# A change to a kernel

A Trainium2 kernel in raw Bass. Each change is traced through the code before it is run; then its result is given, and at the end why.

## The inputs

From the reference program:

~~~python
kernel_name = 'mk_flamingo_gated_d2_seqx_r4_b6da94'
~~~

The reference program's inputs, by name, type and shape:

~~~text
x: float32 [4, 512, 512]
ctx_2048: float32 [4, 512, 512]
mask_BxSxS2_ff0: float32 [4, 512, 512]
g_xattn: float32 [2]
g_ffn: float32 [2]
L0_ffn_w_r: float32 [512]
L0_ffn_b_r: float32 []
L0_ffn_w1: float32 [512, 2048]
L0_ffn_b1: float32 [2048]
L0_ffn_w2: float32 [2048, 512]
L0_ffn_b2: float32 [512]
L1_xattn_wq: float32 [512, 512]
L1_xattn_bq: float32 [512]
L1_xattn_wk: float32 [512, 512]
L1_xattn_bk: float32 [512]
L1_xattn_wv: float32 [512, 512]
L1_xattn_bv: float32 [512]
L1_xattn_wo: float32 [512, 512]
L1_xattn_bo: float32 [512]
L1_ffn_W1: float32 [2048, 512]
L1_ffn_W2: float32 [512, 2048]
~~~

## The kernel

This version passes the check below. Parts that the changes do not touch are left out, as marked.

~~~python
from contextlib import ExitStack
import concourse.bass as bass
from concourse import mybir
F32 = mybir.dt.float32
BF16 = mybir.dt.bfloat16
I32 = mybir.dt.int32
I16 = mybir.dt.int16
F32R = mybir.dt.float32r
FP8 = mybir.dt.float8e4
ALU = mybir.AluOpType
ACT = mybir.ActivationFunctionType
AX = mybir.AxisListType
P = 128
LN_EPS = 1e-5
W8_EPS = 1e-8
BIT_EPS = 1e-5
QMAX = 127.0
ROUND = 1.5 * 2.0 ** 23
# ... lines 19 to 23 left out
def rows(ap, b):
    return tiles(ap[b])
def tiles(ap):
    return ap.rearrange("(t p) c -> p t c", p=P)
class Link:
    def __init__(self, eng, semaphore, per, b):
        self.eng, self.sem, self.per, self.b, self.count = eng, semaphore, per, b, 0
    def wait(self):
        self.eng.wait_ge(self.sem, self.b * self.per + self.count)
    def __call__(self, ins):
        ins.then_inc(self.sem, 1)
        self.count += 1
        self.wait()
def layer_norm_stats(dve, link, src, stats):
    for t in range(src.shape[1]):
        dve.bn_stats(stats[:, t, :], src[:, t, :]).then_inc(link.sem, 1)
        link.count += 1
# ... lines 41 to 51 left out
    for _ in range(NEWTON_STEPS):
# ... lines 53 to 65 left out
):
    with ExitStack() as ctx:
        sh = Shared()
        C = x.shape[2]
        def sb(name, shape, dt=F32):
            return ctx.enter_context(nc.sbuf_tensor(name, shape, dt))
        sh.ident = sb("ident", [P, P])
        sh.ident_b = sb("ident_b", [P, P], BF16)
        sh.ones = sb("ones", [P, P])
        sh.gates = sb("gates", [P, 4])
        sh.w_amax = sb("w_amax", [P, 2, C // P])
        sh.w_scale = sb("w_scale", [P, 2, C // P])
        sh.w_inv = sb("w_inv", [P, 2, C // P])
        sh.psum = [ctx.enter_context(nc.psum_tensor(f"psum{i}", [P, 512], F32)) for i in range(8)]
        sh.psum_b = [t[:, :].bitcast(BF16) for t in sh.psum]
        sh.psum_i = [t[:, :].bitcast(I16) for t in sh.psum]
        sh.x_mid = [nc.dram_tensor(f"x_mid{b}_dram", (x.shape[1], C), F32, kind="Internal").ap() for b in range(x.shape[0])]
        DF = w1.shape[1]
        sh.bw1T = sb("bw1T", [P, C // P, DF], FP8)
# ... lines 85 to 90 stand in the diff
        layer1(nc, sh, ctx_in, mask, bq, bk, bv, bo, out)
def layer0(nc, sh, x, ctx_in, g_xattn, g_ffn, w_r, b_r, w1, b1, w2, b2, wq, wk, wv, wo, bw1, bw2):
    B, S, C = x.shape
    DF = w1.shape[1]
    T = S // P
    CT_ = C // P
    FT = DF // P
    PAIRS = FT // 2
    KEEP = S // 2
    JT = KEEP // P
    SIG_SCALE = float(S) ** -0.5
    assert B == CT_
    ident, ident_b, ones, gates, psum, psum_b = sh.ident, sh.ident_b, sh.ones, sh.gates, sh.psum, sh.psum_b
    gate_x0, gate_f0 = gates[:, 0:1], gates[:, 2:3]
    with ExitStack() as ctx:
        def sb(name, shape, dt=F32):
            return ctx.enter_context(nc.sbuf_tensor(name, shape, dt))
# ... lines 108 to 110 left out
        def at(name, shape, dt, offset):
            return nc.alloc_sbuf_tensor_at(name, shape, dt, offset=offset)
        def sem(name):
# ... lines 114 to 119 stand in the diff
        xnr_ff = at("xnr_ff", [P, T, XW], F32, xn_at)
        parts_at = region("parts_at", 16 * K + 128)
        xn_hi = at("xn_hi", [P, T, C], F32R, parts_at)
        xn_lo = at("xn_lo", [P, T, C], F32R, parts_at + 8 * K)
        w_in = [at(f"w_in{i}", [P, CT_, C], F32, sh.front + 8 * K * i) for i in range(4)]
        w_whole = at("w_whole", [P, 2, CT_, C], BF16, sh.front + 40 * K)
        x_sel = [at("x_sel0", [P, JT, C], F32, parts_at + 12 * K + 128), at("x_sel1", [P, JT, C], F32, x_sel1_at)]
        w1_lo_at = region("w1_lo_at", 32 * K)
        w2_at = region("w2_at", 32 * K + 128)
        ctxT_at = region("ctxT_at", 16 * K)
        sig_at = region("sig_at", 16 * K)
# ... lines 131 to 133 left out
        b1_col = sb("b1_col", [P, FT])
        b2_row = sb("b2_row", [P, C])
# ... lines 136 to 142 stand in the diff
        rstd = sb("rstd", [P, T])
        nr_a = sb("nr_a", [P, T])
        nr_b = sb("nr_b", [P, T])
        stats_r = sb("stats_r", [P, T, 6])
        mv_r = sb("mv_r", [P, T, 2])
        rstd_r = sb("rstd_r", [P, T])
        c_in = at("c_in", [P, T, C], F32, w2_at)
        c_hi = at("c_hi", [P, T, C], F32R, w2_at + 8 * K)
        c_lo = at("c_lo", [P, T, C], F32R, w2_at + 16 * K)
        xnr_first = at("xnr_first", [P, T, XW], F32, w2_at + 24 * K)
# ... lines 153 to 159 left out
        BWC = FT * C // 4
        bw_raw = at("bw_raw", [P, BWC], F32, sig_at + 8 * K)
# ... lines 162 to 164 left out
        bw_inv = sb("bw_inv", [P, 2])
        round_cols = sb("round_cols", [P, 2])
# ... lines 167 to 174 stand in the diff
        rank_i = sb("rank_i", [P, T], I32)
        token_i = sb("token_i", [P, T], I32)
# ... lines 177 to 179 left out
        sel_dram = [nc.dram_tensor(f"sel_dram{b}", (KEEP, XW), F32, kind="Internal").ap() for b in range(B)]
# ... lines 181 to 187 left out
        bw_inv_ready = sem("bw_inv_ready")
# ... lines 189 to 192 left out
        round_ready = sem("round_ready")
# ... lines 194 to 200 stand in the diff
        chain_b = sem("chain_b")
# ... lines 202 to 207 left out
        c_lo_ready = sem("c_lo_ready")
        ctxT_psum = sem("ctxT_psum")
        ctxT_hi_ready = sem("ctxT_hi_ready")
        ctxT_lo_ready = sem("ctxT_lo_ready")
        sig_psum = sem("sig_psum")
# ... lines 213 to 215 left out
        xattn_psum = sem("xattn_psum")
        x1_ready = sem("x1_ready")
# ... lines 218 to 221 left out
        xn_sel_stored = sem("xn_sel_stored")
        xn_sel_loaded = sem("xn_sel_loaded")
        xsel_psum = sem("xsel_psum")
        xsel_hi_ready = sem("xsel_hi_ready")
        xsel_lo_ready = sem("xsel_lo_ready")
        ids_ready = sem("ids_ready")
        x_sel_loaded = sem("x_sel_loaded")
        x_sel_ready = sem("x_sel_ready")
        b2_ready = sem("b2_ready")
        h_psum = sem("h_psum")
        h_ready = sem("h_ready")
        osel_psum = sem("osel_psum")
        x2_ready = sem("x2_ready")
# ... lines 235 to 241 stand in the diff
        CHAIN_B = LN_LINKS + 3 * T + 1
        FIRST_TURN = 11
        def chunk(i, k):
            if i == 0:
                return (bw_raw[:, :].rearrange("p (t c) -> p t c", t=FT // 4),
                        bw1[BWC // C * P * k:BWC // C * P * (k + 1), :].rearrange("(t p) c -> p t c", p=P))
            return bw_raw[:, :], bw2[P * k:P * (k + 1), :]
        def bwT_half(i, n):
            k, half = divmod(n, 2)
# ... lines 251 to 253 left out
        def xnr(b):
            return xnr_first if b == 0 else xnr_ff
        def sel_bank(i):
            return psum[(2, 3)[i]] if i < 2 else psum[(5, 6)[i % 2]]
        with nc.Block() as block:
            @block.gpsimd
            def _(pool):
# ... lines 261 to 272 left out
                def select(b):
                    for t in range(T):
                        pool.wait_ge(index_ready, b * T + t + 1)
# ... lines 276 to 311 stand in the diff
            @block.sync
            def _(sp):
                sp.dma_start(xres[:, 0, :, :], rows(x, 0)).then_inc(x_loaded, 16)
                sp.dma_start(c_in[:, :, :], rows(ctx_in, 0)).then_inc(c_loaded, 16)
                def next_inputs(b):
                    if b == B - 2:
                        sp.wait_ge(xnr_ready, T)
                        sp.wait_ge(x1_stored, 16)
                    sp.wait_ge(xn_lo_ready, b * T + T)
                    sp.dma_start(xres[:, (b + 1) % 3, :, :], rows(x, b + 1)).then_inc(x_loaded, 16)
                    sp.wait_ge(ctxT_psum, b * CT_ + CT_)
                    sp.wait_ge(c_lo_ready, b * T + T)
                    sp.dma_start(c_in[:, :, :], rows(ctx_in, b + 1)).then_inc(c_loaded, 16)
                def store_x1(b):
# ... lines 326 to 365 stand in the diff
                act.dma_start(gates[:, 2:4], g_ffn.partition_broadcast(P)).then_inc(gates_loaded, 16)
# ... lines 367 to 376 left out
                def sigmoid(b, n):
                    act.wait_ge(sig_psum, b * CT_ + n + 1)
                    act.activation(sig[:, n, :], psum[n][:, :], ACT.Sigmoid, scale=SIG_SCALE).then_inc(sig_ready, 1)
                    act.wait_ge(sig_ready, b * CT_ + n + 1)
                    act.copy(sig_hi[:, n, :], sig[:, n, :]).then_inc(sig_hi_ready, 1)
                def spread_scores(b, bank):
                    act.wait_ge(score_psum, b + 1)
                    act.copy(score_row[min(b, 1)][:, :], bank[:, :]).then_inc(score_row_ready, 1)
# ... lines 385 to 408 left out
                def selected_highs(b):
                    for i in range(2):
                        act.wait_ge(xsel_psum, 2 * b + i + 1)
                        act.copy(xselT_hi[b % 2][:, 2 * i:2 * i + 2, :], sel_bank(2 * b + i)[:, :]).then_inc(xsel_hi_ready, 1)
# ... lines 413 to 441 left out
                def weights(slot):
                    if slot == 0:
                        act.wait_ge(round_ready, 2)
                        load_chunk(0)
                    if 1 <= slot <= 8:
                        magnitude(slot - 1)
                    m, second = divmod(slot - FIRST_TURN, 2)
                    if 0 <= m < 8:
                        if second:
                            whole_chunk(m)
                        else:
                            if m:
                                turned_chunk(m - 1, 0)
                            round_chunk(m)
                    if 1 <= m <= 8:
                        if second:
# ... lines 458 to 488 stand in the diff
                    (l_hi, l_lo), (r_hi, r_lo) = left, right
                    pe.matmul(dst, l_hi, r_hi, start=start, stop=False)
                    pe.matmul(dst, l_hi, r_lo, start=False, stop=False)
                    return pe.matmul(dst, l_lo, r_hi, start=False, stop=stop)
                def cross_attend(b, more):
                    if b == B - 1:
                        pe.wait_ge(score_row_ready, 1)
                    for n in range(CT_):
                        for t in range(T):
                            if n == 0:
                                pe.wait_ge(xn_lo_ready, b * T + t + 1)
                                pe.wait_ge(c_lo_ready, b * T + t + 1)
                            mm = three(psum[n][:, :], [p[:, t, n * P:(n + 1) * P] for p in (xn_hi, xn_lo)],
                                       [p[:, t, :] for p in (c_hi, c_lo)], t == 0, t == T - 1)
                        mm.then_inc(sig_psum, 1)
                        if n == 0:
                            pe.wait_ge(x1_ready, b * T + 1)
# ... lines 506 to 520 left out
                def spread_scores(b, bank):
                    pe.wait_ge(score_ready, b + 1)
                    if b >= 1:
                        pe.wait_ge(x1_ready, B * T + 1)
                    for t in range(T):
                        mm = pe.transpose(bank[:, t * P:(t + 1) * P], score_b[:, t:t + 1].to_broadcast([P, P]), ident[:, :])
                    mm.then_inc(score_psum, 1)
                def turn_selected(b):
                    pe.wait_ge(xn_sel_loaded, 16 * (b + 1))
                    for i in range(2):
                        for c in range(2):
                            for j in range(JT):
                                mm = pe.transpose(sel_bank(2 * b + i)[:, KEEP * c + P * j:KEEP * c + P * (j + 1)],
                                                  xn_sel[:, j, (2 * i + c) * P:(2 * i + c + 1) * P], ident[:, :])
                        mm.then_inc(xsel_psum, 1)
                pe.wait_ge(pool_const, 8)
# ... lines 537 to 568 stand in the diff
                def turn_chunk(m, half):
# ... lines 570 to 579 left out
                def weights(slot):
                    if slot in (9, 11):
                        bw_sums((slot - 9) // 2)
                    m, half = divmod(slot - FIRST_TURN - 2, 2)
# ... lines 584 to 605 stand in the diff
                    layer_norm_stats(dve, link, xres[:, b % 3, :, :], stats)
                def normed(link, b):
# ... lines 608 to 611 left out
                    dve.tensor_scalar(neg_mean[:, :], mv[:, :, 0], -1.0, None, ALU.mult).then_inc(mean_ready, 1)
                    layer_norm_power(dve, link, mv, var, rstd, nr_a, nr_b)
                    dve.memset(primer[:, 1:2], 0.0).then_inc(rstd_ready, 1)
                def centred_lows(b):
                    for t in range(T):
                        dve.wait_ge(xn_hi_ready, b * T + t + 1)
                        dve.scalar_tensor_tensor(xn_lo[:, t, :], xres[:, b % 3, t, :], neg_mean[:, t:t + 1],
                                                 xn_hi[:, t, :].bitcast(F32), ALU.add, ALU.subtract).then_inc(xn_lo_ready, 1)
                def context_lows(b):
                    for t in range(T):
                        dve.wait_ge(c_hi_ready, b * T + t + 1)
                        dve.scalar_tensor_tensor(c_lo[:, t, :], c_in[:, t, :], rstd[:, t:t + 1],
                                                 c_hi[:, t, :].bitcast(F32), ALU.mult, ALU.subtract).then_inc(c_lo_ready, 1)
                def w1_lows(pairs):
                    dve.wait_ge(w1_hi_ready, CT_)
                    for pair in pairs:
                        cols = slice(2 * P * pair, 2 * P * (pair + 1))
                        dve.tensor_tensor(w1_lo[:, :, cols], w1_raw[:, :, cols], w1_hi[:, :, cols].bitcast(F32),
                                          ALU.subtract).then_inc(w1_lo_ready, 1)
                def sig_low(b, n):
                    dve.wait_ge(sig_hi_ready, b * CT_ + n + 1)
                    dve.tensor_tensor(sig_lo[:, n, :], sig[:, n, :], sig_hi[:, n, :].bitcast(F32),
                                      ALU.subtract).then_inc(sig_lo_ready, 1)
                def residual(b):
                    for t in range(T):
                        dve.wait_ge(xattn_psum, b * T + t + 1)
# ... lines 638 to 644 stand in the diff
                        dve.wait_ge(pool_const, 9)
                    else:
                        dve.wait_ge(xn_sel_stored, 16 * T * b)
                    dve.tensor_scalar(xnr(b)[:, :, C:XW], token[:, :].unsqueeze(2).broadcast_to([P, T, XW - C]), 0.0, None,
# ... lines 649 to 655 stand in the diff
                        dve.wait_ge(xnr_ready, b * T + t + 1)
# ... lines 657 to 666 stand in the diff
                                                      ALU.is_gt, ALU.add, accum_out=rank[:, t:t + 1]))
                        dve.tensor_copy(rank_i[:, t:t + 1], rank[:, t:t + 1]).then_inc(index_ready, 1)
                def cross_attend(b, more):
                    if more:
                        link = Link(dve, chain_a, CHAIN_A, b + 1)
                        dve.wait_ge(x_loaded, b * 16 + 32)
                        token_stats(link, b + 1)
                    if b == 1:
                        dve.wait_ge(x1_ready, T + 1)
                        route_stats(first, 0)
                    sig_low(b, 0)
                    for c in range(CT_):
                        dve.wait_ge(ctxT_hi_ready, b * CT_ + c + 1)
                        dve.tensor_tensor(ctxT_lo[:, c, :], psum[4 + c][:, :], ctxT_hi[:, c, :].bitcast(F32),
                                          ALU.subtract).then_inc(ctxT_lo_ready, 1)
# ... lines 682 to 693 left out
                    if b == 1:
                        route_norm(first, 0)
                        dve.wait_ge(consts_loaded, 64)
                        scores(first, 0)
                    if more:
                        residual(b)
                def selected_lows(b):
                    for i in range(2):
                        dve.wait_ge(xsel_hi_ready, 2 * b + i + 1)
# ... lines 703 to 726 stand in the diff
                    link(dve.tensor_reduce(bw_sum[:, i:i + 1], psum[5 + i][:, 0:4], AX.X, ALU.add))
# ... lines 728 to 753 stand in the diff
                link = Link(dve, chain_a, CHAIN_A, 0)
                first = Link(dve, chain_b, CHAIN_B, 0)
# ... lines 756 to 761 left out
                for b in range(B - 1):
                    cross_attend(b, True)
                    if b == 0:
                        dve.wait_ge(consts_loaded, 64)
                        dve.tensor_scalar(b2_row[:, :], b2_row[:, :], gate_f0, None, ALU.mult).then_inc(b2_ready, 1)
                cross_attend(B - 1, False)
# ... lines 768 to 777 stand in the diff
    T = S // P
    CT_ = C // P
    FT = DF // P
# ... lines 781 to 787 left out
    ident, ident_b, ones, psum, psum_b, psum_i = sh.ident, sh.ident_b, sh.ones, sh.psum, sh.psum_b, sh.psum_i
    gate_x1, gate_f1 = sh.gates[:, 1:2], sh.gates[:, 3:4]
    with ExitStack() as ctx:
        def sb(name, shape, dt=F32):
            return ctx.enter_context(nc.sbuf_tensor(name, shape, dt))
# ... lines 793 to 795 left out
        def at(name, shape, dt, offset):
            return nc.alloc_sbuf_tensor_at(name, shape, dt, offset=offset)
        def sem(name):
            return ctx.enter_context(nc.semaphore(name))
        K = 1024
        q4_at = region("q4_at", 32 * K)
# ... lines 802 to 824 left out
        xres = at("xres2", [P, T, C], F32, xres_at)
# ... lines 826 to 873 left out
        xnq = at("xnq", [P, T, C], F32, q4_at)
        qxqT = at("qxqT", [P, CT_, S], BF16, q4_at + 12 * K)
        hact = at("hact", [P, 3, DF], F32, arena)
# ... lines 877 to 883 stand in the diff
        bq_ready = sem("bq_ready")
        chain1 = sem("chain1")
        linear_psum = sem("linear_psum")
        linear_act_ready = sem("linear_act_ready")
        linear_dve_ready = sem("linear_dve_ready")
# ... lines 889 to 892 left out
        ctxT_psum = sem("ctxT_psum2")
# ... lines 894 to 930 left out
        h_psum = sem("h_psum2")
        h_ready = sem("h_ready2")
# ... lines 933 to 959 left out
        LN_LINKS = 2 * T + 3 + 3 * NEWTON_STEPS
# ... lines 961 to 966 left out
        with nc.Block() as block:
            @block.gpsimd
            def _(pool):
# ... lines 970 to 983 left out
            def _(sp):
# ... lines 985 to 1050 left out
            def _(act):
# ... lines 1052 to 1173 left out
            def _(pe):
                for i in range(2):
                    for c in range(CT_):
                        for t in range(CT_):
# ... lines 1178 to 1184 stand in the diff
                            mm = pe.transpose(psum[4 * i + c][:, t * P:(t + 1) * P], w[:, t, c * P:(c + 1) * P], ident[:, :])
                        mm.then_inc(linear_psum, 1)
                pe.wait_ge(linear_act_ready, CT_ + 1)
                for t in range(CT_):
                    mm = pe.transpose(psum[0][:, t * P:(t + 1) * P], sh.w_scale[:, 1, t:t + 1].to_broadcast([P, P]), ident[:, :])
# ... lines 1190 to 1197 left out
                def context(b, c_in):
                    pe.wait_ge(c_loaded, b * 16 + 16)
                    for c in range(CT_):
# ... lines 1201 to 1203 left out
                        mm.then_inc(ctxT_psum, 1)
# ... lines 1205 to 1294 left out
                def up(b, t, more=False):
                    for f in range(FQ):
                        if more and f == 2:
                            pe.wait_ge(q_scaled, (b + 2) * CT_)
                        if t >= 1:
                            pe.wait_ge(h_ready, (b * T + t - 1) * FQ + f + 1)
                        hold(psum[2 + f])
                        for c in range(CT_):
                            mm = pe.matmul(psum[2 + f][:, :], qxT[:, c, t * P:(t + 1) * P],
                                           bw1T[:, c, 512 * f:512 * f + 512], start=(c == 0), stop=(c == CT_ - 1))
                        mm.then_inc(h_psum, 1)
# ... lines 1306 to 1325 left out
                def down(b, t):
                    hold(psum[6 + t % 2])
                    for f in range(FT):
                        mm = pe.matmul(psum[6 + t % 2][:, :], hqT[:, t % 2, f, :], bw2T[:, f, :],
                                       start=(f == 0), stop=(f == FT - 1))
                    mm.then_inc(down_psum, 1)
# ... lines 1332 to 1397 left out
            def _(dve):
# ... lines 1399 to 1515 left out
                def hidden_scales(b, t, link):
                    if t == 0:
                        for f in range(FQ):
                            dve.wait_ge(h_ready, b * T * FQ + f + 1)
                            dve.tensor_reduce(h_part[:, f:f + 1], hact[:, 0, 512 * f:512 * f + 512], AX.X, ALU.max,
                                              apply_absolute_value=True).then_inc(link.sem, 1)
# ... lines 1522 to 1644 left out
    x_mid = nc.dram_tensor("x_mid_dram", shape, _mybir.dt.float32, kind="Internal").ap()
# ... lines 1646 to 1649 left out
~~~

## The check

Each version is built for the chip and then run in the instruction-level simulator with its race detector on. The run must end, and the outputs must be finite and agree with the reference within bounds. A version can fail by a data race, a semaphore race, a deadlock, NaN or inf, wrong values, a read of memory that it has not written, or a refusal by the build. The simulator fills memory that was never written with NaN and refuses most reads of bytes that still belong to an earlier tile.

## Change 1, to the kernel above

~~~diff
--- before.py
+++ after.py
@@ -85,6 +85,8 @@
         sh.bw2T = sb("bw2T", [P, DF // P, C], FP8)
         sh.bw_mean = sb("bw_mean", [P, 2])
         sh.ids = sb("ids", [P, x.shape[0], 2], I32)
+        sh.wk_loaded = ctx.enter_context(nc.semaphore("wk_loaded"))
+        sh.wv_loaded = ctx.enter_context(nc.semaphore("wv_loaded"))
         sh.x2_stored = [ctx.enter_context(nc.semaphore(f"x2_stored_{b}")) for b in range(x.shape[0])]
         sh.front = nc.sbuf_base
         layer0(nc, sh, x, ctx_in, g_xattn, g_ffn, w_r, b_r, w1, b1, w2, b2, wq, wk, wv, wo, bw1, bw2)
@@ -114,6 +116,8 @@
             return ctx.enter_context(nc.semaphore(name))
         K = 1024
         XW = C + 8
+        RING = 3
+        ORDER = [0] + [B - 1] + list(range(1, B - 1))
         xres = sb("xres", [P, 3, T, C])
         xn_at = region("xn_at", 8 * K + 128)
         x_sel1_at = region("x_sel1_at", 4 * K)
@@ -136,7 +140,9 @@
         w1_hi = sb("w1_hi", [P, CT_, DF], F32R)
         w1_raw = at("w1_raw", [P, CT_, DF], F32, w1_lo_at)
         w1_lo = at("w1_lo", [P, CT_, DF], F32R, w1_lo_at)
-        w2_sb = at("w2_sb", [P, FT, C], F32, w2_at)
+        w2_hi = at("w2_hi", [P, FT, C], F32R, w2_at)
+        w2_raw = at("w2_raw", [P, 2 * RING, C], F32, sh.front + 8 * K)
+        w2_lo = at("w2_lo", [P, 2 * RING, C], F32R, sh.front + 8 * K)
         stats = sb("stats", [P, T, 6])
         mv = sb("mv", [P, T, 2])
         var = sb("var", [P, T])
@@ -167,8 +173,10 @@
         xselT_hi = [at(f"xselT_hi{i}", [P, CT_, KEEP], F32R, (parts_at, ctxT_at)[i]) for i in range(2)]
         xselT_lo = [at(f"xselT_lo{i}", [P, CT_, KEEP], F32R, (parts_at, ctxT_at)[i] + 4 * K) for i in range(2)]
         xn_sel = at("xn_sel", [P, JT, XW], F32, parts_at + 8 * K)
-        RING = 8
-        hT = at("hT", [P, RING, KEEP], F32, sig_at)
+        h_at = (sig_at, sig_at + 4 * K, sh.front + 20 * K)
+        h_hi = [at(f"h_hi{i}", [P, 2, KEEP], F32R, h_at[i]) for i in range(RING)]
+        h_raw = [at(f"h_raw{i}", [P, 2, KEEP], F32, h_at[i] + 2 * K) for i in range(RING)]
+        h_lo = [at(f"h_lo{i}", [P, 2, KEEP], F32R, h_at[i] + 2 * K) for i in range(RING)]
         score = sb("score", [P, T])
         score_b = sb("score_b", [P, T])
         rank = sb("rank", [P, T])
@@ -194,7 +202,13 @@
         w1_loaded = sem("w1_loaded")
         w1_hi_ready = sem("w1_hi_ready")
         w1_lo_ready = sem("w1_lo_ready")
-        w2_loaded = [sem(f"w2_loaded_{i}") for i in range(4)]
+        w2_loaded = [sem(f"w2_loaded_{i}") for i in range(RING)]
+        w2_hi_ready = sem("w2_hi_ready")
+        w2_lo_ready = sem("w2_lo_ready")
+        w2_used = sem("w2_used")
+        h_hi_ready = sem("h_hi_ready")
+        h_lo_ready = sem("h_lo_ready")
+        x1_loaded = sem("x1_loaded")
         x_loaded = sem("x_loaded")
         c_loaded = sem("c_loaded")
         chain_a = sem("chain_a")
@@ -235,7 +249,8 @@
         x1_stored = sem("x1_stored")
         xnr_ready = sem("xnr_ready")
         x2_stored = sh.x2_stored
-        w_loaded = [sem(f"w_loaded_{n}") for n in ("wv", "wq", "wo", "wk")]
+        wq_loaded = sem("wq_loaded")
+        wo_loaded = sem("wo_loaded")
         chain_w = sem("chain_w")
         LN_LINKS = 2 * T + 3 + 3 * NEWTON_STEPS
         CHAIN_A = LN_LINKS
@@ -276,36 +291,48 @@
                         pool.indirect_dma_start(
                             sel_dram[b][:, :], bass.IndirectOffsetOnAxis(ap=rank_i[:, t:t + 1], axis=0),
                             xnr(b)[:, t, :], None, bounds_check=KEEP - 1, oob_is_err=False).then_inc(xn_sel_stored, 16)
-                def fetch(b):
-                    pool.wait_ge(xn_sel_loaded, 16 * (b + 1))
-                    pool.tensor_copy(sh.ids[:, b, :], xn_sel[:, :, C]).then_inc(ids_ready, 1)
-                    pool.wait_ge(ids_ready, b + 1)
+                def load_selected(k):
+                    pool.wait_ge(xn_sel_stored, 16 * T * (k + 1))
+                    if k >= 1:
+                        pool.wait_ge(xsel_psum, 2 * k)
+                        pool.wait_ge(ids_ready, k)
+                    else:
+                        pool.wait_ge(sig_psum, B * CT_)
+                    pool.dma_start(xn_sel[:, :, :], sel_dram[k].rearrange("(j p) c -> p j c", p=P)).then_inc(xn_sel_loaded, 16)
+                def fetch(k):
+                    b = ORDER[k]
+                    pool.wait_ge(xn_sel_loaded, 16 * (k + 1))
+                    pool.tensor_copy(sh.ids[:, k, :], xn_sel[:, :, C]).then_inc(ids_ready, 1)
+                    pool.wait_ge(ids_ready, k + 1)
                     pool.wait_ge(x1_stored, 16 * (b + 1))
-                    if b >= 2:
-                        pool.wait_ge(x2_stored[b - 2], 16 * JT)
+                    if k >= 2:
+                        pool.wait_ge(x2_stored[ORDER[k - 2]], 16 * JT)
                     for j in range(JT):
                         pool.indirect_dma_start(
-                            x_sel[b % 2][:, j, :], None, sh.x_mid[b][:, :],
-                            bass.IndirectOffsetOnAxis(ap=sh.ids[:, b, j:j + 1], axis=0)).then_inc(x_sel_loaded, 16)
-                    pool.wait_ge(x_sel_loaded, 16 * JT * (b + 1))
-                    if b == 0:
+                            x_sel[k % 2][:, j, :], None, sh.x_mid[b][:, :],
+                            bass.IndirectOffsetOnAxis(ap=sh.ids[:, k, j:j + 1], axis=0)).then_inc(x_sel_loaded, 16)
+                    pool.wait_ge(x_sel_loaded, 16 * JT * (k + 1))
+                    if k == 0:
                         pool.wait_ge(b2_ready, 1)
-                    pool.tensor_tensor(x_sel[b % 2][:, :, :], x_sel[b % 2][:, :, :],
+                    pool.tensor_tensor(x_sel[k % 2][:, :, :], x_sel[k % 2][:, :, :],
                                        b2_row[:, :].unsqueeze(1).broadcast_to([P, JT, C]), ALU.add).then_inc(x_sel_ready, 1)
-                def put_back(b):
+                def put_back(k):
+                    b = ORDER[k]
                     for j in range(JT):
-                        pool.wait_ge(x2_ready, b * JT + j + 1)
+                        pool.wait_ge(x2_ready, k * JT + j + 1)
                         pool.indirect_dma_start(
-                            sh.x_mid[b][:, :], bass.IndirectOffsetOnAxis(ap=sh.ids[:, b, j:j + 1], axis=0),
-                            x_sel[b % 2][:, j, :], None).then_inc(x2_stored[b], 16)
+                            sh.x_mid[b][:, :], bass.IndirectOffsetOnAxis(ap=sh.ids[:, k, j:j + 1], axis=0),
+                            x_sel[k % 2][:, j, :], None).then_inc(x2_stored[b], 16)
                 for k in range(CT_):
                     pool.wait_ge(c_loaded, 16 * (k + 1))
                     pool.dma_start(w1_raw[:, k, :], w1[k * P:(k + 1) * P, :]).then_inc(w1_loaded, 16)
                     pool.wait_ge(w1_loaded, 16 * (k + 1))
                 select(0)
+                load_selected(0)
                 fetch(0)
                 for b in range(1, B):
                     select(b)
+                    load_selected(b)
                     fetch(b)
                     put_back(b - 1)
                 put_back(B - 1)
@@ -326,40 +353,46 @@
                     sp.wait_ge(x1_ready, b * T + T + 1)
                     sp.dma_start(tiles(sh.x_mid[b]), xres[:, b % 3, :, :]).then_inc(x1_stored, 16)
                     sp.wait_ge(x1_stored, 16 * (b + 1))
-                def load_selected(b):
-                    sp.wait_ge(xn_sel_stored, 16 * T * (b + 1))
-                    if b >= 1:
-                        sp.wait_ge(xsel_psum, 2 * b)
-                        sp.wait_ge(ids_ready, b)
-                    else:
-                        sp.wait_ge(sig_psum, B * CT_)
-                    sp.dma_start(xn_sel[:, :, :], sel_dram[b].rearrange("(j p) c -> p j c", p=P)).then_inc(xn_sel_loaded, 16)
-                def load_weight(n, b):
-                    sp.wait_ge(xn_sel_stored, 16 * T * (b + 1))
-                    w = (wv, wq, wo, wk)[n]
-                    sp.dma_start(w_in[n][:, :, :], w.rearrange("(t p) c -> p t c", p=P)).then_inc(w_loaded[n], 16)
+                def load_w2(g):
+                    k, p = divmod(g, PAIRS)
+                    if g >= RING:
+                        k0, p0 = divmod(g - RING, PAIRS)
+                        if p0 == PAIRS - 1:
+                            sp.wait_ge(osel_psum, (k0 + 1) * JT)
+                        else:
+                            sp.wait_ge(w2_used, k0 * (PAIRS - 1) + p0 + 1)
+                    i = g % RING
+                    sp.dma_start(w2_raw[:, 2 * i:2 * i + 2, :], w2[2 * P * p:2 * P * (p + 1), :].rearrange("(f p) c -> p f c", p=P)
+                                 ).then_inc(w2_loaded[i], 16)
+                def load_x1(k):
+                    sp.wait_ge(xnr_ready, k * T)
+                    sp.dma_start(xres[:, 0, :, :], tiles(sh.x_mid[ORDER[k]])).then_inc(x1_loaded, 16)
+                def load_weight(n, w, loaded):
+                    sp.dma_start(w_in[n][:, :, :], w.rearrange("(t p) c -> p t c", p=P)).then_inc(loaded, 16)
                 next_inputs(0)
                 next_inputs(1)
                 store_x1(0)
                 next_inputs(2)
                 store_x1(1)
-                def load_w2(i):
-                    sp.dma_start(w2_sb[:, 4 * i:4 * i + 4, :], w2[4 * P * i:4 * P * (i + 1), :].rearrange("(f p) c -> p f c", p=P)
-                                 ).then_inc(w2_loaded[i], 16)
                 store_x1(B - 2)
-                sp.wait_ge(ctxT_psum, B * CT_)
-                sp.wait_ge(c_lo_ready, B * T)
-                load_w2(0)
-                load_selected(0)
-                for i in range(1, 4):
-                    load_w2(i)
+                for g in range(RING):
+                    load_w2(g)
                 store_x1(B - 1)
-                for b in range(1, B):
-                    load_selected(b)
-                    load_weight(b, b)
-                load_weight(0, B - 1)
-                for loaded in w_loaded:
-                    sp.wait_ge(loaded, 16)
+                for g in range(RING, B * PAIRS):
+                    load_w2(g)
+                    k, p = divmod(g, PAIRS)
+                    if p == 3 and k + 2 < B:
+                        load_x1(k + 2)
+                    if g == (B - 2) * PAIRS + 3:
+                        sp.wait_ge(xnr_ready, B * T)
+                        load_weight(0, wq, wq_loaded)
+                    if g == (B - 1) * PAIRS:
+                        sp.wait_ge(xn_sel_stored, 16 * T * B)
+                        load_weight(3, wo, wo_loaded)
+                sp.wait_ge(w2_used, (B - 1) * (PAIRS - 1) + PAIRS - 2)
+                load_weight(2, wk, sh.wk_loaded)
+                sp.wait_ge(osel_psum, B * JT)
+                load_weight(1, wv, sh.wv_loaded)
             @block.scalar
             def _(act):
                 act.dma_start(gates[:, 0:2], g_xattn.partition_broadcast(P)).then_inc(gates_loaded, 16)
@@ -458,31 +491,41 @@
                             turned_chunk(m - 1, 1)
                         elif m == 8:
                             turned_chunk(m - 1, 0)
-                def gelu(b, pair):
-                    act.wait_ge(h_psum, b * PAIRS + pair + 1)
+                def w2_high(g):
+                    act.wait_ge(w2_loaded[g % RING], 16 * (g // RING) + 16)
+                    if g == PAIRS - 2:
+                        act.wait_ge(xn_sel_stored, 16 * T)
+                    i = g % RING
+                    act.copy(w2_hi[:, 2 * g:2 * g + 2, :], w2_raw[:, 2 * i:2 * i + 2, :]).then_inc(w2_hi_ready, 1)
+                def gelu(g):
+                    act.wait_ge(h_psum, g + 1)
+                    if g == RING - 1:
+                        act.wait_ge(x1_stored, 16 * (B - 1))
                     for i in range(2):
-                        f = 2 * pair + i
-                        act.activation(hT[:, f % RING, :], psum[2 + pair % 2][:, KEEP * i:KEEP * (i + 1)],
+                        f = 2 * (g % PAIRS) + i
+                        act.activation(h_raw[g % RING][:, i, :], psum[2 + g % 2][:, KEEP * i:KEEP * (i + 1)],
                                        ACT.Gelu_apprx_tanh, bias=b1_col[:, f:f + 1]).then_inc(h_ready, 1)
+                def hidden_high(g):
+                    act.wait_ge(h_ready, 2 * g + 2)
+                    act.copy(h_hi[g % RING][:, :, :], h_raw[g % RING][:, :, :]).then_inc(h_hi_ready, 1)
                 for b in range(B - 1):
                     cross_attend(b, True)
                 cross_attend(B - 1, False)
+                for g in range(RING):
+                    w2_high(g)
                 selected_highs(0)
                 act.wait_ge(consts_loaded, 64)
-                gelu(0, 0)
-                weights(0)
-                for b in range(B):
-                    for pair in range(1, PAIRS):
-                        gelu(b, pair)
-                        if b + 1 < B and pair == 3:
-                            spread_scores(b + 1, psum[4])
-                        if pair < PAIRS - 1 or b + 1 == B:
-                            weights(b * PAIRS + pair)
-                    if b + 1 < B:
-                        selected_highs(b + 1)
-                        weights(b * PAIRS + PAIRS - 1)
-                        gelu(b + 1, 0)
-                        weights((b + 1) * PAIRS)
+                for g in range(B * PAIRS):
+                    k, p = divmod(g, PAIRS)
+                    if k + 1 < B and p == 3:
+                        spread_scores(k + 1, psum[4])
+                    gelu(g)
+                    hidden_high(g)
+                    if RING <= g < PAIRS:
+                        w2_high(g)
+                    if k + 1 < B and p == PAIRS - 1:
+                        selected_highs(k + 1)
+                    weights(g)
             @block.tensor
             def _(pe):
                 def three(dst, left, right, start, stop):
@@ -537,32 +580,37 @@
                 for b in range(B - 1):
                     cross_attend(b, True)
                 cross_attend(B - 1, False)
-                def up(b, pair):
-                    if b == 0:
-                        pe.wait_ge(w1_lo_ready, pair + 1)
+                def up(g):
+                    k, p = divmod(g, PAIRS)
+                    if k == 0:
+                        pe.wait_ge(w1_lo_ready, p + 1)
+                    if p == 0:
+                        pe.wait_ge(xsel_hi_ready, 2 * k + 2)
+                        pe.wait_ge(xsel_lo_ready, 2 * k + 2)
+                    if g >= 2:
+                        pe.wait_ge(h_ready, 2 * (g - 1))
                     for i in range(2):
-                        f = 2 * pair + i
+                        f = 2 * p + i
                         for c in range(CT_):
-                            mm = three(psum[2 + pair % 2][:, KEEP * i:KEEP * (i + 1)],
-                                       [p[:, c, f * P:(f + 1) * P] for p in (w1_hi, w1_lo)],
-                                       [p[b % 2][:, c, :] for p in (xselT_hi, xselT_lo)], c == 0, c == CT_ - 1)
+                            mm = three(psum[2 + g % 2][:, KEEP * i:KEEP * (i + 1)],
+                                       [w[:, c, f * P:(f + 1) * P] for w in (w1_hi, w1_lo)],
+                                       [x[k % 2][:, c, :] for x in (xselT_hi, xselT_lo)], c == 0, c == CT_ - 1)
                     mm.then_inc(h_psum, 1)
-                def down(b, pair):
-                    pe.wait_ge(h_ready, b * FT + 2 * pair + 2)
-                    if pair == 0 and b:
-                        pe.wait_ge(x2_ready, b * JT)
-                    if b == 0 and pair % 2 == 0:
-                        pe.wait_ge(w2_loaded[pair // 2], 16)
-                    for f in (2 * pair, 2 * pair + 1):
+                def down(g):
+                    k, p = divmod(g, PAIRS)
+                    pe.wait_ge(h_lo_ready, g + 1)
+                    pe.wait_ge(w2_lo_ready, g + 1)
+                    if p == 0 and k:
+                        pe.wait_ge(x2_ready, k * JT)
+                    for i in range(2):
+                        f = 2 * p + i
                         for j in range(JT):
-                            mm = pe.matmul(psum[j][:, :], hT[:, f % RING, j * P:(j + 1) * P], w2_sb[:, f, :],
-                                           start=(f == 0), stop=(f == FT - 1))
+                            mm = three(psum[j][:, :], [h[g % RING][:, i, j * P:(j + 1) * P] for h in (h_hi, h_lo)],
+                                       [w2_hi[:, f, :], w2_lo[:, 2 * (g % RING) + i, :]], f == 0, f == FT - 1)
                             if f == FT - 1:
                                 mm.then_inc(osel_psum, 1)
-                def first_up(b):
-                    pe.wait_ge(xsel_hi_ready, 2 * b + 2)
-                    pe.wait_ge(xsel_lo_ready, 2 * b + 2)
-                    up(b, 0)
+                    if p < PAIRS - 1:
+                        mm.then_inc(w2_used, 1)
                 def bw_sums(i):
                     pe.wait_ge(magnitude_ready, 4 * i + 4)
                     pe.matmul(psum[5 + i][:, 0:4], ones[:, :], bw_part[:, i, :], start=True, stop=True).then_inc(bw_sum_psum, 1)
@@ -584,22 +632,20 @@
                     if 0 <= m < 8:
                         turn_chunk(m, half)
                 turn_selected(0)
-                first_up(0)
-                for b in range(B):
-                    for pair in range(1, PAIRS):
-                        up(b, pair)
-                        if b + 1 < B and pair == PAIRS - 1:
-                            if b == 1:
-                                pe.wait_ge(bw_inv_ready, 2)
-                            turn_selected(b + 1)
-                        weights(b * PAIRS + pair)
-                        down(b, pair - 1)
-                        if b + 1 < B and pair == 3:
-                            spread_scores(b + 1, psum[4])
-                    down(b, PAIRS - 1)
-                    if b + 1 < B:
-                        first_up(b + 1)
-                        weights((b + 1) * PAIRS)
+                for g in range(B * PAIRS):
+                    k, p = divmod(g, PAIRS)
+                    up(g)
+                    if k + 1 < B and p == PAIRS - 1:
+                        if k == 1:
+                            pe.wait_ge(bw_inv_ready, 2)
+                        turn_selected(k + 1)
+                    weights(g)
+                    if g >= 2:
+                        down(g - 2)
+                    if k + 1 < B and p == 2:
+                        spread_scores(k + 1, psum[4])
+                down(B * PAIRS - 2)
+                down(B * PAIRS - 1)
             @block.vector
             def _(dve):
                 def token_stats(link, b):
@@ -638,7 +684,9 @@
                         dve.scalar_tensor_tensor(xres[:, b % 3, t, :], psum[4 + t][:, :], gate_x0, xres[:, b % 3, t, :],
                                                  ALU.mult, ALU.add).then_inc(x1_ready, 1)
                 def route_stats(link, b):
-                    layer_norm_stats(dve, link, xres[:, b % 3, :, :], stats_r)
+                    if b >= 2:
+                        dve.wait_ge(x1_loaded, 16 * (b - 1))
+                    layer_norm_stats(dve, link, xres[:, 0, :, :], stats_r)
                 def route_norm(link, b):
                     layer_norm_root(dve, link, stats_r, mv_r, var, rstd_r, nr_a, nr_b)
                     if b == 0:
@@ -649,7 +697,7 @@
                                       ALU.add).then_inc(link.sem, 1)
                     link.count += 1
                     for t in range(T):
-                        dve.tensor_scalar(xnr(b)[:, t, 0:C], xres[:, b % 3, t, :], mv_r[:, t, 0:1], rstd_r[:, t:t + 1],
+                        dve.tensor_scalar(xnr(b)[:, t, 0:C], xres[:, 0, t, :], mv_r[:, t, 0:1], rstd_r[:, t:t + 1],
                                           ALU.subtract, ALU.mult).then_inc(xnr_ready, 1)
                 def scores(link, b):
                     for t in range(T):
@@ -657,10 +705,10 @@
                         link(dve.tensor_tensor_reduce(rank_a[min(b, 1)][:, :], xnr(b)[:, t, 0:C], w_r_row[:, :], 1.0, 0.0, ALU.mult, ALU.add,
                                                       score[:, t:t + 1]))
                     dve.tensor_scalar(score_b[:, :], score[:, :], b_r_col[:, 0:1], None, ALU.add).then_inc(score_ready, 1)
-                def ranks(link, b):
+                def ranks(link, b, rows=range(T)):
                     dve.wait_ge(score_row_ready, b + 1)
                     dve.wait_ge(score_ready, b + 1)
-                    for t in range(T):
+                    for t in rows:
                         link(dve.scalar_tensor_tensor(rank_a[min(b, 1)][:, :], score_row[min(b, 1)][:, :], score_b[:, t:t + 1], earlier[:, t, :],
                                                       ALU.is_equal, ALU.mult))
                         link(dve.scalar_tensor_tensor(rank_a[min(b, 1)][:, :], score_row[min(b, 1)][:, :], score_b[:, t:t + 1], rank_a[min(b, 1)][:, :],
@@ -703,24 +751,36 @@
                         dve.tensor_tensor(xselT_lo[b % 2][:, 2 * i:2 * i + 2, :], sel_bank(2 * b + i)[:, :],
                                           xselT_hi[b % 2][:, 2 * i:2 * i + 2, :].bitcast(F32),
                                           ALU.subtract).then_inc(xsel_lo_ready, 1)
-                def whole_weights():
-                    link = Link(dve, chain_w, 0, 0)
-                    dve.wait_ge(x_sel_ready, B)
-                    for i in range(2):
-                        w = w_in[1 + i]
-                        dve.wait_ge(w_loaded[1 + i], 16)
-                        link(dve.tensor_reduce(sh.w_amax[:, i, :], w[:, :, :], AX.X, ALU.max, apply_absolute_value=True))
-                        link(dve.tensor_scalar(sh.w_scale[:, i, :], sh.w_amax[:, i, :], 1.0 / QMAX, W8_EPS,
-                                               ALU.mult, ALU.max))
-                        link(dve.reciprocal(sh.w_inv[:, i, :], sh.w_scale[:, i, :]))
-                        for t in range(CT_):
-                            dve.tensor_scalar(w[:, t, :], w[:, t, :], sh.w_inv[:, i, t:t + 1], ROUND,
-                                              ALU.mult, ALU.add).then_inc(link.sem, 1)
-                            link.count += 1
-                        link.wait()
-                        if i == 0:
-                            dve.wait_ge(x2_stored[B - 2], 16 * JT)
-                        link(dve.tensor_scalar(w_whole[:, i, :, :], w[:, :, :], -ROUND, None, ALU.add))
+                wq_w, wo_w = w_in[0], w_in[3]
+                def weight_scales(i, link):
+                    dve.wait_ge((wq_loaded, wo_loaded)[i], 16)
+                    link(dve.tensor_reduce(sh.w_amax[:, i, :], (wq_w, wo_w)[i][:, :, :], AX.X, ALU.max, apply_absolute_value=True))
+                    link(dve.tensor_scalar(sh.w_scale[:, i, :], sh.w_amax[:, i, :], 1.0 / QMAX, W8_EPS,
+                                           ALU.mult, ALU.max))
+                    link(dve.reciprocal(sh.w_inv[:, i, :], sh.w_scale[:, i, :]))
+                def round_weights(i, link):
+                    w = (wq_w, wo_w)[i]
+                    for t in range(CT_):
+                        dve.tensor_scalar(w[:, t, :], w[:, t, :], sh.w_inv[:, i, t:t + 1], ROUND,
+                                          ALU.mult, ALU.add).then_inc(link.sem, 1)
+                        link.count += 1
+                def whole_weights(i, link):
+                    link.wait()
+                    if i == 0:
+                        dve.wait_ge(x_sel_ready, B)
+                        dve.wait_ge(x2_stored[ORDER[B - 2]], 16 * JT)
+                    link(dve.tensor_scalar(w_whole[:, i, :, :], (wq_w, wo_w)[i][:, :, :], -ROUND, None, ALU.add))
+                def w2_low(g):
+                    i = g % RING
+                    dve.wait_ge(w2_loaded[i], 16 * (g // RING) + 16)
+                    dve.wait_ge(w2_hi_ready, min(g + 1, PAIRS))
+                    f = 2 * (g % PAIRS)
+                    dve.tensor_tensor(w2_lo[:, 2 * i:2 * i + 2, :], w2_raw[:, 2 * i:2 * i + 2, :],
+                                      w2_hi[:, f:f + 2, :].bitcast(F32), ALU.subtract).then_inc(w2_lo_ready, 1)
+                def hidden_low(g):
+                    dve.wait_ge(h_hi_ready, g + 1)
+                    dve.tensor_tensor(h_lo[g % RING][:, :, :], h_raw[g % RING][:, :, :],
+                                      h_hi[g % RING][:, :, :].bitcast(F32), ALU.subtract).then_inc(h_lo_ready, 1)
                 def bw_unit(i):
                     link = Link(dve, chain_bw, 2, i)
                     dve.wait_ge(bw_sum_psum, i + 1)
@@ -728,26 +788,48 @@
                     link(dve.tensor_scalar(sh.bw_mean[:, i:i + 1], bw_sum[:, i:i + 1], 1.0 / (DF * C), BIT_EPS,
                                            ALU.mult, ALU.max))
                     dve.reciprocal(bw_inv[:, i:i + 1], sh.bw_mean[:, i:i + 1]).then_inc(bw_inv_ready, 1)
-                def feed_forward(b, more):
-                    if more:
-                        link = Link(dve, chain_b, CHAIN_B, b + 1)
-                        route_stats(link, b + 1)
-                        route_norm(link, b + 1)
-                        scores(link, b + 1)
-                        if b == 1:
+                def put_together(k):
+                    dve.wait_ge(x_sel_ready, k + 1)
+                    for j in range(JT):
+                        dve.wait_ge(osel_psum, k * JT + j + 1)
+                        dve.scalar_tensor_tensor(x_sel[k % 2][:, j, :], psum[j][:, :], gate_f0, x_sel[k % 2][:, j, :],
+                                                 ALU.mult, ALU.add).then_inc(x2_ready, 1)
+                def route_next(k, p, link):
+                    n = k + 1
+                    if p == 0:
+                        if n == 1:
+                            route_stats(link, n)
+                        route_norm(link, n)
+                    elif p == 1:
+                        scores(link, n)
+                        if k == 0:
+                            w1_lows(range(4, 6))
+                        if k == 1:
                             bw_unit(0)
-                        ranks(link, b + 1)
+                    elif p == 2 and k == 0:
+                        w1_lows(range(6, PAIRS))
+                    elif p == 3:
+                        ranks(link, n, range(2))
+                    elif p == 4:
+                        ranks(link, n, range(2, T))
                         assert link.count == CHAIN_B
-                        if b == 1:
+                        if k == 1:
                             bw_unit(1)
-                        selected_lows(b + 1)
-                    else:
-                        whole_weights()
-                    dve.wait_ge(x_sel_ready, b + 1)
-                    for j in range(JT):
-                        dve.wait_ge(osel_psum, b * JT + j + 1)
-                        dve.scalar_tensor_tensor(x_sel[b % 2][:, j, :], psum[j][:, :], gate_f0, x_sel[b % 2][:, j, :],
-                                                 ALU.mult, ALU.add).then_inc(x2_ready, 1)
+                    elif p == PAIRS - 1:
+                        selected_lows(n)
+                def round_next(p, link):
+                    if p == 0:
+                        weight_scales(0, link)
+                    elif p == 1:
+                        round_weights(0, link)
+                    elif p == 2:
+                        weight_scales(1, link)
+                    elif p == 3:
+                        whole_weights(0, link)
+                    elif p == 4:
+                        round_weights(1, link)
+                    elif p == 5:
+                        whole_weights(1, link)
                 dve.memset(primer[:, 0:1], 0.0).then_inc(x1_ready, 1)
                 dve.memset(round_cols[:, 0:1], ROUND).then_inc(round_ready, 1)
                 dve.memset(round_cols[:, 1:2], -ROUND).then_inc(round_ready, 1)
@@ -768,10 +850,27 @@
                 assert first.count == CHAIN_B
                 selected_lows(0)
                 residual(B - 1)
-                w1_lows(range(4, PAIRS))
-                for b in range(B - 1):
-                    feed_forward(b, True)
-                feed_forward(B - 1, False)
+                link = Link(dve, chain_b, CHAIN_B, 1)
+                for g in range(B * PAIRS):
+                    k, p = divmod(g, PAIRS)
+                    hidden_low(g)
+                    if g == 0:
+                        for early in range(RING):
+                            w2_low(early)
+                    if k and p == 1:
+                        put_together(k - 1)
+                    if k + 1 < B:
+                        route_next(k, p, link)
+                        if p == PAIRS - 1 and k + 2 < B:
+                            link = Link(dve, chain_b, CHAIN_B, k + 2)
+                            route_stats(link, k + 2)
+                        elif p == PAIRS - 1:
+                            link = Link(dve, chain_w, 0, 0)
+                    else:
+                        round_next(p, link)
+                    if g >= RING:
+                        w2_low(g)
+                put_together(B - 1)
 def layer1(nc, sh, ctx_in, mask, bq, bk, bv, bo, out):
     B, S, C = ctx_in.shape
     DF = sh.bw1T.shape[2]
@@ -877,7 +976,7 @@
         hqT = at("hqT", [P, 2, FT, P], BF16, arena + 24 * K)
         def by_tile(parts):
             return [parts[:, c, :] for c in range(CT_)]
-        wv_in, wq_in, wo_in, wk_in = [at(f"w_in2{i}", [P, CT_, C], F32, q4_at + 8 * K * i) for i in range(4)]
+        _, wv_in, wk_in, _ = [at(f"w_in2{i}", [P, CT_, C], F32, q4_at + 8 * K * i) for i in range(4)]
         w_whole = at("w_whole2", [P, 2, CT_, C], BF16, q4_at + 40 * K)
         bias_cols_loaded = sem("bias_cols_loaded")
         bias_rows_loaded = sem("bias_rows_loaded")
@@ -1178,7 +1277,9 @@
                             mm = pe.transpose(psum_b[4 * i + c][:, t * P:(t + 1) * P], w_whole[:, i, t, c * P:(c + 1) * P],
                                               ident_b[:, :])
                         mm.then_inc(linear_psum, 1)
-                for i, (w, ready) in enumerate(((wk_in, linear_act_ready), (wv_in, linear_dve_ready))):
+                for i, (w, loaded, ready) in enumerate(((wk_in, sh.wk_loaded, linear_act_ready),
+                                                        (wv_in, sh.wv_loaded, linear_dve_ready))):
+                    pe.wait_ge(loaded, 16)
                     for c in range(CT_):
                         pe.wait_ge(ready, c + 1)
                         for t in range(CT_):
~~~

### Trace

1. The hunks, in order.
 - Shared `wk_loaded` and `wv_loaded` are new.
 - `RING = 3`; `ORDER` is [0,3,1,2] for B = 4.
 - `w2_sb` becomes `w2_hi` plus an in-place `w2_raw`/`w2_lo` ring at front+8K. `hT` becomes three h slots.
 - Semaphores for w2, h and x1 are added.
 - Pool takes over `load_selected` and indexes by k.
 - SP gets the `load_w2` ring, `load_x1` and per-weight loads. Its waits on `ctxT_psum` and `c_lo_ready` before the first w2 load go, as do the final waits on the weights.
 - ACT gains `w2_high` and `hidden_high`; PE runs `down` two steps behind `up`.
 - DVE routing reads only `xres[:, 0]`; `ranks` is split; the feed-forward becomes one loop over g.
 - Layer 1 takes wv and wk from slots 1 and 2 and waits on the new semaphores.

2. Layout, with C=512, T=4, KEEP=256, FT=16, PAIRS=8. `xres` occupies front..24K in 8K slots. `w2_raw` is 6*2K = 12K, at 8K..20K. h slot 2 is 20K..24K, and h slots 0 and 1 are sig_at..8K. `bw_raw` starts at sig_at+8K. The w2 ring and the h slots do not overlap one another.

3. Do the first w2 loads overwrite live x1 data? Batches 1 and 2 sit in slots 1 and 2. SP issues g=0..2 after `store_x1(B - 2)`, and each store waits for its full `x1_stored` count. `gelu(2)` waits for `x1_stored` 48 before writing 20K..24K. Nothing reads those slots afterwards, because routing now uses slot 0. Covered.

4. SP lost its waits for c_in and c_lo before the first w2 load, and `w2_high(0..2)` writes w2_at..12K over `c_in` and `c_hi`. ACT's sigmoids for batch 3 wait for `sig_psum` up to 16. PE reached that count after `c_lo_ready` 16, so DVE's reads and PE's reads of `c_hi` are over. PE's transposes of `c_in` are shown only in part; ACT's conversion to `ctxT_hi` consumes them. `xnr_first` begins at w2_at+24K, and `w2_high(6)` waits for `xn_sel_stored` 64.

5. w2 ring. g=3 waits for `w2_used` 1, g=10 (old g=7) for `osel_psum` 2, and g=31 (old 28) for 3*7+5 = 26. DVE's `w2_low(8)` needs `w2_loaded[2]` at 48, the third load of that slot, and `w2_hi_ready` 8. One load is in flight per slot, and `down(g-3)` precedes the reload. PE runs `down(g-3)` in iteration g-1, so `w2_high(g)` and `w2_low(g)` in iteration g close no cycle.

6. h ring. `gelu(g)` waits for `up(g)`, which PE issues after `down(g-3)`. The Trainium skill says matmuls complete in program order, so the slot is free. `hidden_high` waits for 2g+2, `hidden_low` for g+1 and `down` for g+1. `up(g)` waits for `h_ready` 2(g-1), freeing its bank 2 or 3.

7. Other PSUM. `turn_selected(1)` uses banks 5 and 6 at g=7, after PE's spread at g=2 waited for `x1_ready` 17. `bw_sums(0)` at g=9 comes after `up(8)` saw both xsel counts at 4. `turn_selected(2)` at g=15 waits for `bw_inv_ready` 2, raised at DVE g=12. `down(8)` waits for `x2_ready` 2, raised at DVE g=9. The chunk banks are left out and their slot numbers are unchanged.

8. Pool by k. `ids[:, k]` and `x_sel[k % 2]` agree between fetch and put_back. `fetch(2)` waits for `x2_stored[0]`, and `fetch(1)` for `x1_stored` 64. `put_back(0)` comes after `fetch(1)`, so `x2_ready` from DVE g=9 suffices.

9. `load_x1(2)` waits for `xnr_ready` 8, reached at DVE g=0. `load_x1(3)` waits for 12, reached at g=8. Stats(2) at g=7 waits for `x1_loaded` 16 and stats(3) at g=15 for 32. These reads of slot 0 are guarded by a semaphore.

10. The remaining routing read is n=1. It now means batch 3, computed in place in slot 0 by `residual(B - 1)` as `dve.scalar_tensor_tensor(xres[:, b % 3, t, :], ...).then_inc(x1_ready, 1)`, raising x1_ready to 14..17. At g=0, `route_stats(link, 1)` issues `bn_stats(... xres[:, 0, :, :] ...)`. Its only wait is under `if b >= 2`, so n=1 has none, and `layer_norm_stats` waits on nothing. Does another wait order the write before the read?
 - `hidden_low(0)` waits for `h_hi_ready` 1, which goes back to PE `up(0)`. That waits for `w1_lo_ready` and xsel counts, all raised before the residual.
 - `w2_low(0..2)` waits for loads issued after `store_x1(2)`, which needs `x1_ready` 13, and for ACT copies that never see 17.
 - `store_x1(3)` and PE's spread at g=2 do wait for 17, but nothing DVE waits for before `route_stats` comes from them.
 - `cross_attend` waits for batch 3 reach only 13 through PE.
 So no edge shows that `x1_ready` reached 17.

11. Is DVE program order enough? The Trainium skill's Vector page says DRAIN does not make a same-engine read-after-write safe and that the dependency needs a semaphore. It also reports that one intervening DVE op removed staleness on the chip, and four such ops stand here. That is a timing observation; none of the four waits on the residual. The passing code puts `dve.wait_ge(x1_ready, T + 1)` before batch 0's stats even though `token_stats` lies between. The old n=1 read batch 1, whose count of 9 was covered by the 13 seen through PE and `xattn_psum`. The changed slot lost that cover.

12. Weights. wq goes to slot 0 after `xnr_ready` 16, and wo to `xnr_ff` after `xn_sel_stored` 256. wk at 16K..24K waits for `w2_used` 27, which is `down(29)`, the last user of w2 slot 2 and h slot 2. wv at 8K..16K waits for `osel_psum` 8. `w_whole` at 40K..48K is written from g=27, after the last reads of `xselT[0]` and `xn_sel`. Layer 1's slots 1 and 2 match if `q4_at` equals `sh.front`, which is not shown.

13. Links. `CHAIN_B` still totals LN_LINKS+13, because the two `ranks` parts add up to T rows. The bases 1, 2, 3 follow one another, and `chain_w` starts afterwards.

14. The rings, counts and lifetimes hold. What stands out is the unordered read of batch 3's x1 by `bn_stats` after `residual(B - 1)`, present on every schedule since no wait covers it. The forecast is a data race on `xres` slot 0; the remaining doubt is whether the detector accepts DVE order across the four intervening instructions.

Verdict before the run: it fails with a data race (chance of passing: 24 in 100).

### Result

The version failed with a data race.

~~~text
RaceCondition: Single-core race (core 0)
READ(xres) without proper synchronization with prior op WRITE(xres) which is DVE instruction #221, but this READ is only synchronized with DVE instructions through #220.
Prior Instruction I-3275 : DVE TensorScalarPtr wait:S[xattn_psum]>=13 out=[dt.float32@xres_set:[[6144, 128], [1, 512]]] in=[dt.float32@psum4_set:[[512, 128], [1, 512]], dt.float32@gates_set:[[4, 128], [1, 1]], dt.float32@xres_set:[[6144, 128], [1, 512]]] op0=AluOpType.mult reverse0=False op1=AluOpType.add reverse1=False apply_transpose=False is_tensor_scalar_addr=False is_scalar_tensor_tensor=True is_tensor_tensor_scan=False negate_second_output=False  update:S[x1_ready]++1
Current Instruction I-3293 : DVE BNStats out=[dt.float32@stats_r_set:[[24, 128], [1, 6]]] in=[dt.float32@xres_set:[[6144, 128], [1, 512]]]  update:S[chain_b]++1
~~~

## Trying a fix

Step 10 found this fault. I-3275, waiting for `xattn_psum` 13, is `residual(B - 1)` at t = 0, DVE #221; I-3293 is the first `bn_stats` of `route_stats(link, 1)`, synchronized only through #220. A repair must supply `x1_ready` 17, that is `B * T + 1`, before all four tile reads.

~~~diff
--- before.py
+++ after.py
@@ -685,4 +685,6 @@
                                                  ALU.mult, ALU.add).then_inc(x1_ready, 1)
                 def route_stats(link, b):
+                    if b == 1:
+                        dve.wait_ge(x1_ready, B * T + 1)
                     if b >= 2:
                         dve.wait_ge(x1_loaded, 16 * (b - 1))
~~~

The primer gives `x1_ready` 1 and four residuals of T tiles bring it to 17, so the wait covers every write of batch 3's x1. Those increments are issued earlier on DVE and depend on nothing later, so no cycle arises, and no later increment disturbs the count. `route_norm` reads the slot after the same wait. The remaining risk is a fault further on that this early race hid, in the rings, the Pool order or the left-out layer 1 lines. Chance of passing: 79 in 100.

The patched version passed the check.

The run confirms that the wait for `x1_ready` 17 removes the race and that no other fault stops the check; the patched version was not run on a chip. The patch cures the fault and keeps all of the change. It holds DVE only for its own earlier writes. "Must supply `x1_ready` 17 ... before all four tile reads" is too strong: row t alone needs 14 + t, so per-row waits inside the statistics would also do.

## Why change 1 failed

The rule comes from the message and the Trainium skill's Vector page: queue order is not completion, so a same-engine read-after-write on DVE needs a wait or an explicit drain. In the passing kernel n = 1 read batch 1 in slot 1, whose count 9 was covered by PE's wait for 13 ahead of `xattn_psum`.

Four DVE instructions stand between the last residual row and the read. The page measured that one intervening op removed the staleness, so harm on a chip is unlikely, though that is an observation on trn2 and no guarantee; not run.

The trace in hindsight. The forecast before the first run was right. Step 10 decided it, and step 11 gave the rule and what had covered the old read. The failing run settles the doubt of step 14: the detector does not accept DVE order across the intervening instructions. Steps 4, 7 and 12 touch left-out lines (the context transposes, the chunk banks, `q4_at`); the finding needs none of them. Step 10's claim for `w1_lo_ready` also rests on the left-out early `w1_lows` call. The patched version passed with the one wait added, so the check found no second fault behind the first.

To carry over. When a change reorders batches or moves a read to another buffer slot, find the last write of that slot again, even on the same engine, and check that a semaphore wait before the read covers that write's own count rather than the count that protected the old slot.
